# A change to a kernel

A Trainium2 kernel in raw Bass. Each change is traced through the code before it is run; then its result is given, and at the end why.

## The inputs

From the reference program:

~~~python
kernel_name = 'mk_early_fusion_d1_tok_img768_r4_543e65'
~~~

The reference program's inputs, by name, type and shape:

~~~text
x: float32 [32, 3, 224, 224]
txt: float32 [32, 77, 192]
L0_tok_w: float32 [192, 768]
L0_tok_b: float32 [192]
L0_tok_cls_token: float32 [1, 1, 192]
L0_tok_pos_embedding: float32 [1, 730, 192]
L0_attn_qkv_w: float32 [576, 192]
L0_attn_qkv_b: float32 [576]
L0_attn_qkv_B: float32 [576, 192]
L0_attn_proj_w: float32 [192, 192]
L0_attn_proj_b: float32 [192]
L0_attn_proj_B: float32 [192, 192]
L0_ffn_slot_params: float32 [192, 8, 4]
L0_ffn_scale: float32 []
L0_ffn_W_down: float32 [8, 192, 24]
L0_ffn_b_down: float32 [8, 24]
L0_ffn_W_up: float32 [8, 24, 192]
L0_ffn_b_up: float32 [8, 192]
~~~

## The kernel

This version passes the check below. Parts that the changes do not touch are left out, as marked.

~~~python
from contextlib import ExitStack
import concourse.bass as bass
from concourse import mybir
ALU = mybir.AluOpType
ACT = mybir.ActivationFunctionType
AX = mybir.AxisListType
F32 = mybir.dt.float32
BF16 = mybir.dt.bfloat16
C, IMG, P, S, D = 3, 224, 16, 8, 192
G = (IMG - P) // S + 1
BG = IMG // S
TXT = 77
NH, HD = 12, 16
NEXP, SLOTS, HID = 8, 4, 24
NS = NEXP * SLOTS
N = G * G + 1 + TXT
NT = 7
# ... lines 18 to 23 left out
NP = N + 1
HF = NP // 2
KB = 6
KR = KB * HD
KS = KR + 2
NG = NH // 4
UNITS = NG * NT
TILES = UNITS * 4
# ... lines 32 to 44 stand in the diff
    m_filled=86, m_drained=84, m_chain=2, shift_ready=1,
    c_filled=21, c_drained=21, c_chain=25, ln2_pool=8, x2_ready=1, disp_exp=1, comb_exp=1, diag_ready=1,
    hidden_ready=1, out_written=80,
)
def early_fusion(nc, B, t, scr_parts, scr_shift, out):
    with ExitStack() as ctx:
        def sb(name, shape, dt=F32):
            return ctx.enter_context(nc.sbuf_tensor(name, shape, dt))
        sem = {name: ctx.enter_context(nc.semaphore(name)) for name in PER}
        params_loaded = ctx.enter_context(nc.semaphore("params_loaded"))
# ... lines 55 to 77 left out
        held = sb("held", [1, 8])
# ... lines 79 to 87 left out
        f = sb("f", [96, 2, NP])
        r = sb("r", [96, 2, NP])
        parts = sb("parts", [96, 2, 3, NP], BF16)
# ... lines 91 to 96 stand in the diff
        probs = sb("probs", [TL, 2, 4, NP])
        den = sb("den", [128, NP])
        rec = sb("rec", [128, NP])
        oT = sb("oT", [128, NG, NP])
# ... lines 101 to 128 left out
        y = sb("y", [TL, NT, D])
        ps_s = ctx.enter_context(nc.psum_tensor("ps_s", [128, 2, 2, 512], F32))
# ... lines 131 to 144 stand in the diff
        quads = [(half, ts) for half in range(2) for ts in ((0, 1, 2, 3), (4, 5, 6))]
        block = ctx.enter_context(nc.Block())
        @block.sync
        def _(sp):
            load = lambda dst, src: sp.dma_start(dst, src).then_inc(params_loaded, 16)
            load(w_conv[:], t["w_conv"])
# ... lines 151 to 156 left out
            load(ident[:], t["ident"])
            load(w_p[:], t["w_p"])
            load(slots[:], t["slots"])
            load(scale_c[:], t["slot_scale"].partition_broadcast(96))
            load(w_down[:], t["w_down"])
            load(b_down[:], t["b_down"])
# ... lines 163 to 177 stand in the diff
                sp.dma_start(h[TGL + 1:TL, half, NT - 1, :], src[TX * (NT - 1):]).then_inc(sem["txt_loaded"], 16)
# ... lines 179 to 186 stand in the diff
                for first, dst, which in ((0, Qs, Q_PARTS), (2, Ks, K_PARTS)):
                    src = scr_parts[first:first + 2].rearrange("c (h d) s n -> d (c h) s n", d=HD)
                    for b, part in enumerate(which):
                        sp.dma_start(dst[HD * b:HD * b + HD, half], src[:, 4 * g:4 * g + 4, part])\
                            .then_inc(sem[signal], 16)
            def load_shift(g, half):
                sp.dma_start(Qs[KR:KS, half], scr_shift[:, 4 * g:4 * g + 4])\
                    .then_inc(sem[f"shift_loaded_{g}"], 16)
# ... lines 195 to 212 stand in the diff
                put(dst[0:1], y[TGL:TGL + 1, NT - 1])
# ... lines 214 to 216 left out
            sp.wait_ge(setup_done, 1)
            for half in range(2):
# ... lines 219 to 225 stand in the diff
                    load_txt(i + 1, 1 - parity)
# ... lines 227 to 246 stand in the diff
                step(2 * j + 1, True, True, True, 1)
# ... lines 248 to 252 left out
            sp.wait_ge(sem["out_written"], PER["out_written"] * B)
        @block.tensor
        def _(pe):
# ... lines 256 to 265 stand in the diff
                        o = bank[0:g * G, n * D:n * D + D]
                        for q, (dr, dc) in enumerate(((0, 0), (0, 1), (1, 0), (1, 1))):
                            last = mm(o, xa[:, dc, G * (r0 + dr):G * (r0 + dr + g)], w_conv[:, q],
                                      start=(q == 0), stop=False, skip_group_check=True)
                        for dr in range(2):
                            last = mm(o, xb[:, G * (r0 + dr):G * (r0 + dr + g)], w_conv[:, 4 + dr],
                                      start=False, stop=(dr == 1), skip_group_check=True)
# ... lines 273 to 279 stand in the diff
                                                   xn[0:rows(tile), tile, 96 * hf:96 * hf + 96],
                                                   ident[0:rows(tile), 0:rows(tile)])
                    last.then_inc(sem["a_filled"], 1)
                elif k < 16:
                    c, hf = divmod(k - 8, 2)
                    for kk in range(2):
# ... lines 286 to 293 stand in the diff
                                      w_v[0:kp, kk], start=(kk == 0), stop=(kk == 1), skip_group_check=True)
# ... lines 295 to 311 stand in the diff
                                                   x2[0:rows(tile), tile, 96 * hf:96 * hf + 96],
                                                   ident[0:rows(tile), 0:rows(tile)])
                elif k < 10:
                    hf = k - 8
                    for kk in range(2):
                        last = mm(bank[0:NS, 0:HF], slots[:, kk], x2T[:, kk, hf * HF:hf * HF + HF],
                                  start=(kk == 0), stop=(kk == 1))
                elif k == 10:
                    for tile in range(NT):
                        for kk in range(2):
# ... lines 322 to 333 stand in the diff
                elif k == 14:
                    for hf in range(2):
                        for tile in range(NT):
                            m = rows(tile)
                            last = mm(bank[0:96, hf * NS:hf * NS + NS], x2[0:m, tile, 96 * hf:96 * hf + 96],
                                      disp[0:m, tile], start=(tile == 0), stop=(tile == NT - 1), skip_group_check=True)
                elif k == 15:
                    for m in range(2):
                        for kk in range(2):
# ... lines 343 to 349 stand in the diff
                    for n, tile in enumerate(pairs[k - 17]):
                        last = mm(bank[0:TL, n * D:n * D + D], cT[:, TS * tile:TS * tile + TL], yt[:],
                                  start=True, stop=True, skip_group_check=True)
                last.then_inc(sem["c_filled"], 1)
            def scores(b, unit, heads, half):
# ... lines 355 to 364 stand in the diff
                    last.then_inc(sem["s_filled"], 1)
# ... lines 366 to 376 stand in the diff
                                  probs[0:m, (half + unit) % 2, j, hf * HF:hf * HF + HF],
# ... lines 378 to 402 stand in the diff
                    last.then_inc(sem["m_filled"], 1)
            def step(i, prep, att, fin, parity):
                if att:
                    scores(i, 0, range(4), parity)
                for s in range(UNITS):
                    if att and s + 1 < UNITS:
                        scores(i, s + 1, (0, 1), parity)
                    if fin and c_at[s]:
# ... lines 411 to 424 stand in the diff
            with pe.Fori(0, (B - 2) // 2) as j:
# ... lines 426 to 430 left out
        def _(act):
            def exps(b, unit, half):
                g, tile = divmod(unit, NT)
# ... lines 434 to 454 stand in the diff
            def step(i, prep, att, fin, parity):
                if att:
                    exps(i, 0, parity)
# ... lines 458 to 470 stand in the diff
            act.preload_act_table_set("natural_log_exp_and_others")
# ... lines 472 to 480 left out
        def _(dve):
# ... lines 482 to 490 left out
            V.memset(x2T[:, :, N:NP], 0.0)
            V.memset(Ks[KR:KS].rearrange("p a t d -> p (a t d)"), 1.0)
            V.memset(v[:, :, :, :, HD:HD + 1].rearrange("p a t g d -> p (a t g) d"), 1.0)
            V.memset(ps_o[:], 0.0)
            V.memset(neg[:], 0.0)
# ... lines 496 to 502 stand in the diff
            link(V.tensor_tensor(sq[:], slots[:], slots[:], ALU.mult))
            link(V.tensor_reduce(nrm[:], sq[:].rearrange("p k (e s) -> p k s e", e=NEXP), axis=AX.X, op=ALU.add))
# ... lines 505 to 507 left out
            link(V.tensor_scalar(nrm[:], nrm[:], scale_c[:], None, ALU.mult))
            for kk in range(2):
                last = V.tensor_tensor(slots[:, kk].rearrange("p (e s) -> p e s", e=NEXP),
                                       slots[:, kk].rearrange("p (e s) -> p e s", e=NEXP),
                                       nrm[:, kk].unsqueeze(1).to_broadcast([96, NEXP, SLOTS]), ALU.mult)
            last.then_inc(setup_done, 1)
# ... lines 514 to 524 stand in the diff
                    hf, tiles = quads[k - 4]
                    c0 = TS * tiles[0]
                    c1 = TS * tiles[-1] + rows(tiles[-1])
                    V.tensor_copy(xnT[0:96, hf, c0:c1], ps_a[0:96, 0:c1 - c0]).then_inc(sem["a_drained"], 1)
# ... lines 529 to 552 stand in the diff
                last.then_inc(sem[chain], 1)
            def normalise(dst, src, agg, factor, ready):
                for tile in range(NT):
                    last = V.tensor_scalar(dst[:, tile], src[:, tile], agg[:, tile, 0:1], factor[:, tile:tile + 1],
                                           ALU.subtract, ALU.mult)
                last.then_inc(sem[ready], 1)
# ... lines 559 to 589 stand in the diff
            step_count = [0]
# ... lines 591 to 599 stand in the diff
                    drained(V.tensor_tensor(h2[:, t0:t0 + n], ps_c[0:TL, 0:n * D].rearrange("p (t d) -> p t d", d=D),
                                            h[:, half, t0:t0 + n], ALU.add))
                elif k < 8:
                    hf, tiles = quads[k - 4]
                    c0 = TS * tiles[0]
                    c1 = TS * tiles[-1] + rows(tiles[-1])
                    drained(V.tensor_copy(x2T[:, hf, c0:c1], ps_c[0:96, 0:c1 - c0]))
                elif k < 10:
# ... lines 608 to 614 stand in the diff
                    chain(V.tensor_reduce(cmax[:], logits, axis=AX.X, op=ALU.max), c)
                    drained(V.tensor_tensor(lc[:], logits, cmax[:].unsqueeze(2).to_broadcast([TL, NT, NS]),
                                            ALU.subtract))
                elif k == 11:
                    drained(V.tensor_copy(disp[:].rearrange("p t s -> p (t s)"), ps_c[0:TL, 0:NT * NS]))
                elif k < 14:
# ... lines 621 to 624 left out
                elif k == 14:
                    drained(V.tensor_copy(xt[:].rearrange("p a s -> p (a s)"), ps_c[0:96, 0:2 * NS]))
# ... lines 627 to 648 stand in the diff
                chain(V.tensor_scalar(uc[:], u[:], 0.5 ** 0.5, ERF_MAX, ALU.mult, ALU.min), c)
                chain(V.tensor_scalar(uc[:], uc[:], -ERF_MAX, None, ALU.max), c)
                chain(V.tensor_tensor(u2[:], uc[:], uc[:], ALU.mult), c)
                chain(V.tensor_scalar(pn[:], u2[:], ERF_NUM[0], None, ALU.mult), c)
                for coef in ERF_NUM[1:-1]:
                    chain(V.scalar_tensor_tensor(pn[:], pn[:], coef, u2[:], ALU.add, ALU.mult), c)
# ... lines 655 to 659 left out
                chain(V.reciprocal(pd[:], pd[:]), c)
                chain(V.tensor_tensor(pn[:], pn[:], pd[:], ALU.mult), c)
                chain(V.scalar_tensor_tensor(pn[:], pn[:], 1.0, u[:], ALU.add, ALU.mult), c)
                V.scalar_tensor_tensor(hm[:], pn[:], 0.5, mask[:], ALU.mult, ALU.mult).then_inc(sem["hidden_ready"], 1)
            def step(i, prep, att, fin, parity):
                step_count[0] = 0
# ... lines 666 to 679 stand in the diff
                            carry(1)
                            for tile in range(NT):
                                last = V.bn_aggr(mv2[:, tile], st2[:, tile])
# ... lines 683 to 695 stand in the diff
                    if fin:
                        for k in c_at[s][1:]:
                            finish(i - 1, k, 1 - parity)
# ... lines 699 to 705 stand in the diff
                step(2 * j + 1, True, True, True, 1)
# ... lines 707 to 710 left out
        def _(pool):
            G_ = nc.gpsimd
            pool.wait_ge(setup_dve, 3)
# ... lines 714 to 722 stand in the diff
                    lambda: G_.tensor_tensor(ve2[:, 0:NT], mv2[:, :, 1], const[0:TL, 3, 0:NT], ALU.add),
                    lambda: G_.tensor_tensor(rstd2[:, 0:NT], ve2[:, 0:NT], const[0:TL, 0, 0:NT], ALU.pow),
                    lambda: G_.tensor_tensor(nr2[:, 0:NT], mv2[:, :, 1], const[0:TL, 5, 0:NT], ALU.mult),
                    lambda: G_.tensor_tensor(nr2[:, 0:NT], nr2[:, 0:NT], const[0:TL, 1, 0:NT], ALU.pow),
                    lambda: G_.tensor_tensor(nr2[:, 0:NT], nr2[:, 0:NT], rstd2[:, 0:NT], ALU.mult),
                    lambda: G_.tensor_tensor(nr2[:, 0:NT], nr2[:, 0:NT], const[0:TL, 4, 0:NT], ALU.add),
# ... lines 729 to 742 stand in the diff
                if fin:
                    layernorm2(i - 1)
                if prep:
# ... lines 746 to 755 left out
def kernel(**inputs):
    import numpy as np
# ... lines 758 to 764 stand in the diff
    w = inp["L0_tok_w"].reshape(D, C, 2, S, 2, S).transpose(2, 4, 1, 3, 5, 0).reshape(2, 2, C * S * S, D)
    w_conv = np.stack([w[0, 0, :128], w[0, 1, :128], w[1, 0, :128], w[1, 1, :128],
                       np.concatenate([w[0, 0, 128:], w[0, 1, 128:]]),
                       np.concatenate([w[1, 0, 128:], w[1, 1, 128:]])], axis=1)
# ... lines 769 to 782 left out
    arrays = {
# ... lines 784 to 786 left out
        "cls": np.concatenate([inp["L0_tok_cls_token"].reshape(1, 1, D), position[:1][None]], axis=1),
        "slots": halves(inp["L0_ffn_slot_params"].reshape(D, NS)),
        "slot_scale": inp["L0_ffn_scale"].reshape(1),
        "w_down": halves(inp["L0_ffn_W_down"].transpose(1, 0, 2).reshape(D, D)),
# ... lines 791 to 796 stand in the diff
    arrays = {f"in_{k}": np.ascontiguousarray(v) for k, v in arrays.items()}
    nc = bacc.Bacc("TRN2", target_bir_lowering=False, num_devices=1)
    nc.disable_value_cache = True
    t = {k[3:]: nc.dram_tensor(k, v.shape, mybir.dt.from_np(v.dtype), kind="ExternalInput").ap()
         for k, v in arrays.items()}
    scr_parts = nc.dram_tensor("scr_parts", [4, 96, 3, NP], BF16, kind="Internal").ap()
    scr_shift = nc.dram_tensor("scr_shift", [2, NH, NP], BF16, kind="Internal").ap()
# ... lines 804 to 807 left out
~~~

## The check

Each version is built for the chip and then run in the instruction-level simulator with its race detector on. The run must end, and the outputs must be finite and agree with the reference within bounds. A version can fail by a data race, a semaphore race, a deadlock, NaN or inf, wrong values, a read of memory that it has not written, or a refusal by the build. The simulator fills memory that was never written with NaN and refuses most reads of bytes that still belong to an earlier tile. The race detector takes semaphore waits and drains, with what follows from them, as order. Queue order serves between TensorE's matmuls and transposes, except in the row-tile case below; on another engine it does not order a compute instruction's write after an earlier compute instruction's read, whatever the distance. It also counts as data races, when nothing orders them, two engines on one PSUM bank and 32-partition quadrant, reads included; two matmuls from different row tiles of one tiling mode into one bank and quadrant; and two Pool instructions in which different Q7 cores both read or both write the same 16 partitions, the cores being counted from each operand's start partition. A wait on an engine's compute instruction covers its earlier compute instructions. Most reads of SBUF or PSUM bytes last written under another tensor's name are refused, padding included.

## Change 1, to the kernel above

~~~diff
--- before.py
+++ after.py
@@ -32,13 +32,14 @@
 Q_PARTS = (0, 0, 1, 1, 0, 2)
 K_PARTS = (0, 1, 0, 1, 2, 0)
 LN_EPS, L2_EPS = 1e-5, 1e-6
+LIMIT = 36.0
 ERF_NUM = (0.00022905065861350646, 0.0034082910107109506, 0.050955695062380861, 0.18520832239976145,
            1.128379143519084)
 ERF_DEN = (-1.1791602954361697e-7, 0.000023547966471313185, 0.0010179625278914885, 0.014070470171167667,
            0.11098505178285362, 0.49746925110067538, 1.0)
 ERF_MAX = 3.7439211627767994
 PER = dict(
-    x_loaded=48, txt_loaded=32, a_filled=20, a_drained=20, a_chain=2, ln1_pool=2, xn_ready=1,
+    x_loaded=48, txt_loaded=32, a_filled=21, a_drained=21, a_chain=2, bound_chain=3, flag_ready=1, flag_seen=3, ln1_pool=2, xn_ready=1,
     hi_ready=8, r_ready=8, mid_ready=4, parts_ready=4, parts_written_0=32, parts_written_1=32,
     group_loaded_0=192, group_loaded_1=192, group_loaded_2=192, m_loaded=384, shift_written=16,
     shift_loaded_0=16, shift_loaded_1=16, shift_loaded_2=16, s_filled=84, exp_done=84, pv_done=21, o_bcast=3, o_guess=6, o_chain=6, o_ready=3,
@@ -91,6 +92,11 @@
         Qs = sb("Qs", [KS, 2, 4, NP], BF16)
         Ks = sb("Ks", [KS, 2, 4, NP], BF16)
         v = sb("v", [TL, 2, NT, NH, HD + 1])
+        top = sb("top", [96, 4, 2])
+        bound = sb("bound", [96, 2])
+        most = sb("most", [1, 1])
+        flag = sb("flag", [1, 2], mybir.dt.int32)
+        head_rows = sb("head_rows_sb", [96, 6])
         mx = sb("mx", [TL, NT, NH])
         neg = sb("neg", [NH, NP])
         shift = sb("shift", [NH, 2, NP], BF16)
@@ -131,14 +137,14 @@
         ps_o = ctx.enter_context(nc.psum_tensor("ps_o", [128, 2, 512], F32))
         ps_a = ctx.enter_context(nc.psum_tensor("ps_a", [128, 512], F32))
         ps_c = ctx.enter_context(nc.psum_tensor("ps_c", [128, 512], F32))
-        def wait(eng, name, image, count):
+        def upto(name, image, count):
             value = image * PER[name] + count
-            if not isinstance(value, int) or value > 0:
-                eng.wait_ge(sem[name], value)
+            return max(value, 0) if isinstance(value, int) else value
         def rows(tile):
             return TL if tile == NT - 1 else TS
-        a_slot = [0, 1, 2, 3] + [5, 6, 7, 8] + list(range(9, 17)) + [17, 18, 19, 20]
-        a_at = {slot: k for k, slot in enumerate(a_slot)}
+        a_slot = [0, 1, 2, 3] + [5, 6, 7, 8] + list(range(9, 17)) + [17, 17, 18, 19, 20]
+        a_at = {slot: [k for k, at in enumerate(a_slot) if at == slot] for slot in range(UNITS)}
+        v_fill = {16: 0, 18: 1, 19: 2, 20: 3}
         c_slot = [0, 1, 2, 3] + [5, 6, 7, 8] + [9, 10, 10, 12, 12, 13, 14, 15, 16] + [17, 18, 19, 20]
         c_at = {slot: [k for k, at in enumerate(c_slot) if at == slot] for slot in range(UNITS)}
         pairs = [(0, 1), (2, 3), (4, 5), (6,)]
@@ -163,15 +169,16 @@
             load(w_up[:], t["w_up"])
             load(b_up[:], t["b_up"])
             load(mask[:], t["expert_mask"])
+            load(head_rows[:], t["head_rows"])
             def load_x(a):
-                wait(sp, "a_filled", a - 1, 4)
+                sp.wait_ge(sem["a_filled"], upto("a_filled", a - 1, 4))
                 src = t["x"][bass.ds(a, 1)].rearrange("a s p n -> p (a s) n")
                 sp.dma_start(xa[:], src[0:128]).then_inc(sem["x_loaded"], 16)
                 sp.dma_start(xb[0:64], src[128:192, 0]).then_inc(sem["x_loaded"], 16)
                 sp.dma_start(xb[64:128], src[128:192, 1]).then_inc(sem["x_loaded"], 16)
             def load_txt(a, half):
                 if not isinstance(a, int) or a >= 2:
-                    wait(sp, "c_drained", a - 2, 4)
+                    sp.wait_ge(sem["c_drained"], upto("c_drained", a - 2, 4))
                 src = t["txt"][bass.ds(a, 1)].rearrange("a n d -> (a n) d")
                 sp.dma_start(h[TG:TS, half, 0:NT - 1, :],
                              src[0:TX * (NT - 1)].rearrange("(t r) d -> r t d", r=TX)).then_inc(sem["txt_loaded"], 16)
@@ -179,8 +186,8 @@
             def write_parts(a):
                 for c in range(4):
                     if c == 0:
-                        wait(sp, "group_loaded_2", a, 0)
-                    wait(sp, "parts_ready", a, c + 1)
+                        sp.wait_ge(sem["group_loaded_2"], upto("group_loaded_2", a, 0))
+                    sp.wait_ge(sem["parts_ready"], upto("parts_ready", a, c + 1))
                     sp.dma_start(scr_parts[c], parts[:, c % 2])\
                         .then_inc(sem[f"parts_written_{c % 2}"], 16)
             def load_group(g, half, signal):
@@ -195,18 +202,18 @@
             def load_for_maxima(a, half):
                 for g in (1, 2):
                     if g == 1:
-                        wait(sp, "s_filled", a, 0)
+                        sp.wait_ge(sem["s_filled"], upto("s_filled", a, 0))
                     else:
-                        wait(sp, "m_filled", a, 56)
+                        sp.wait_ge(sem["m_filled"], upto("m_filled", a, 56))
                     load_group(g, half, "m_loaded")
             def send_shift(a, half):
-                wait(sp, "shift_ready", a, 1)
+                sp.wait_ge(sem["shift_ready"], upto("shift_ready", a, 1))
                 sp.dma_start(scr_shift.rearrange("s h n -> h s n"), shift[:]).then_inc(sem["shift_written"], 16)
-                wait(sp, "shift_written", a, 16)
+                sp.wait_ge(sem["shift_written"], upto("shift_written", a, 16))
                 load_shift(0, half)
             def store(c):
                 dst = out[bass.ds(c, 1)].rearrange("a n d -> (a n) d")
-                wait(sp, "c_drained", c, 21)
+                sp.wait_ge(sem["c_drained"], upto("c_drained", c, 21))
                 put = lambda d, s: sp.dma_start(d, s).then_inc(sem["out_written"], 16)
                 put(dst[1:1 + TG * (NT - 1)].rearrange("(t p) d -> p t d", p=TG), y[0:TG, 0:NT - 1])
                 put(dst[1 + TG * (NT - 1):1 + G * G], y[0:TGL, NT - 1])
@@ -219,7 +226,9 @@
                 sp.dma_start(h[TGL:TGL + 1, half, NT - 1, :], cls[0:1, 0, :]).then_inc(cls_placed, 16)
             def step(i, prep, att, fin, parity, ahead=True):
                 if att:
-                    wait(sp, "m_filled", i, 84)
+                    sp.wait_ge(sem["s_filled"], upto("s_filled", i, 0))
+                    sp.wait_ge(sem["m_filled"], upto("m_filled", i, 84))
+                    sp.wait_ge(sem["shift_written"], upto("shift_written", i, 16))
                     load_group(1, 1 - parity, "group_loaded_1")
                     load_shift(1, 1 - parity)
                 if prep:
@@ -227,20 +236,27 @@
                     if ahead:
                         load_x(i + 2)
                 if att:
-                    wait(sp, "s_filled", i, 28)
+                    sp.wait_ge(sem["s_filled"], upto("s_filled", i, 28))
                     load_group(2, parity, "group_loaded_2")
                     load_shift(2, parity)
                 if prep:
                     write_parts(i + 1)
-                    wait(sp, "s_filled", i, 56)
+                    sp.wait_ge(sem["s_filled"], upto("s_filled", i, 56))
                     for c in range(2):
-                        wait(sp, f"parts_written_{c}", i + 1, 32)
+                        sp.wait_ge(sem[f"parts_written_{c}"], upto(f"parts_written_{c}", i + 1, 32))
                     load_group(0, 1 - parity, "group_loaded_0")
+                if prep:
+                    sp.wait_ge(sem["flag_ready"], upto("flag_ready", i + 1, 1))
+                    sp.sem_inc(sem["flag_seen"], 1)
+                    with sp.If(sp.value_load(flag[0:1, 1 - parity:2 - parity]) > 0):
+                        load_for_maxima(i + 1, parity)
+                        send_shift(i + 1, 1 - parity)
+                    with sp.Else():
+                        sp.sem_inc(sem["m_loaded"], PER["m_loaded"])
+                        sp.dma_start(scr_shift, t["no_shift"]).then_inc(sem["shift_written"], 16)
+                        sp.dma_start(Qs[KR:KS, 1 - parity], t["no_shift"][:, 0:4]).then_inc(sem["shift_loaded_0"], 16)
                 if fin:
                     store(i - 1)
-                if prep:
-                    load_for_maxima(i + 1, parity)
-                    send_shift(i + 1, 1 - parity)
             step(-1, True, False, False, 1)
             step(0, True, True, False, 0)
             with sp.Fori(0, (B - 2) // 2 - 1) as j:
@@ -256,10 +272,10 @@
             mm = nc.tensor.matmul
             def prepare(a, k, half):
                 bank = ps_a
-                wait(pe, "a_drained", a, k)
+                pe.wait_ge(sem["a_drained"], upto("a_drained", a, k))
                 if k < 4:
                     if k == 0:
-                        wait(pe, "x_loaded", a, 48)
+                        pe.wait_ge(sem["x_loaded"], upto("x_loaded", a, 48))
                     for n, tile in enumerate(pairs[k]):
                         g = 3 if tile == NT - 1 else GR
                         r0 = GR * tile
@@ -273,7 +289,7 @@
                     last.then_inc(sem["a_filled"], 1)
                 elif k < 8:
                     if k == 4:
-                        wait(pe, "xn_ready", a, 1)
+                        pe.wait_ge(sem["xn_ready"], upto("xn_ready", a, 1))
                     hf, tiles = quads[k - 4]
                     for n, tile in enumerate(tiles):
                         last = nc.tensor.transpose(bank[0:96, n * TS:n * TS + rows(tile)],
@@ -286,8 +302,14 @@
                         last = mm(bank[0:96, 0:HF], w_qk[:, kk, 96 * c:96 * c + 96], xnT[0:96, kk, hf * HF:hf * HF + HF],
                                   start=(kk == 0), stop=(kk == 1))
                     last.then_inc(sem["a_filled"], 1)
+                elif k == 17:
+                    pe.wait_ge(sem["bound_chain"], upto("bound_chain", a, 3))
+                    for c in range(2):
+                        last = mm(bank[0:1, 6 * c:6 * c + 6], bound[:, c:c + 1], head_rows[:], start=True, stop=True,
+                                  skip_group_check=True)
+                    last.then_inc(sem["a_filled"], 1)
                 else:
-                    for n, tile in enumerate(pairs[k - 16]):
+                    for n, tile in enumerate(pairs[v_fill[k]]):
                         for kk in range(2):
                             kp = 96 + kk
                             last = mm(bank[0:TL, n * D:n * D + D], xnT[0:kp, kk, TS * tile:TS * tile + TL],
@@ -295,17 +317,17 @@
                     last.then_inc(sem["a_filled"], 1)
             def finish(c, k):
                 bank = ps_c
-                wait(pe, "c_drained", c, k)
+                pe.wait_ge(sem["c_drained"], upto("c_drained", c, k))
                 if k < 4:
                     if k == 0:
-                        wait(pe, "o_ready", c, 3)
+                        pe.wait_ge(sem["o_ready"], upto("o_ready", c, 3))
                     for n, tile in enumerate(pairs[k]):
                         for g in range(NG):
                             last = mm(bank[0:TL, n * D:n * D + D], oT[:, g, TS * tile:TS * tile + TL], w_p[:, g],
                                       start=(g == 0), stop=(g == NG - 1), skip_group_check=True)
                 elif k < 8:
                     if k == 4:
-                        wait(pe, "x2_ready", c, 1)
+                        pe.wait_ge(sem["x2_ready"], upto("x2_ready", c, 1))
                     hf, tiles = quads[k - 4]
                     for n, tile in enumerate(tiles):
                         last = nc.tensor.transpose(bank[0:96, n * TS:n * TS + rows(tile)],
@@ -322,12 +344,12 @@
                             last = mm(bank[0:TL, tile * NS:tile * NS + NS], x2T[:, kk, TS * tile:TS * tile + TL],
                                       slots[:, kk], start=(kk == 0), stop=(kk == 1), skip_group_check=True)
                 elif k == 11:
-                    wait(pe, "diag_ready", c, 1)
+                    pe.wait_ge(sem["diag_ready"], upto("diag_ready", c, 1))
                     for tile in range(NT):
                         last = mm(bank[0:TL, tile * NS:tile * NS + NS], lT[:, TS * tile:TS * tile + TL], diag[:],
                                   start=True, stop=True, skip_group_check=True)
                 elif k < 14:
-                    wait(pe, "comb_exp", c, 1)
+                    pe.wait_ge(sem["comb_exp"], upto("comb_exp", c, 1))
                     for n, tile in enumerate(quads[k - 12][1]):
                         last = nc.tensor.transpose(bank[0:NS, n * TS:n * TS + rows(tile)], lc[0:rows(tile), tile],
                                                    ident[0:rows(tile), 0:rows(tile)])
@@ -343,7 +365,7 @@
                             last = mm(bank[0:96, m * NS:m * NS + NS], w_down[:, kk, 96 * m:96 * m + 96], xt[:, kk],
                                       start=(kk == 0), stop=(kk == 1), skip_group_check=True)
                 elif k == 16:
-                    wait(pe, "hidden_ready", c, 1)
+                    pe.wait_ge(sem["hidden_ready"], upto("hidden_ready", c, 1))
                     for m in range(2):
                         last = mm(bank[0:NS, 0:D], hm[:, m], w_up[:, m], start=(m == 0), stop=(m == 1))
                 else:
@@ -355,10 +377,10 @@
                 g, tile = divmod(unit, NT)
                 for j in heads:
                     n = 4 * unit + j
-                    wait(pe, "exp_done", b, n - 1)
+                    pe.wait_ge(sem["exp_done"], upto("exp_done", b, n - 1))
                     if tile == 0 and j == 0:
-                        wait(pe, f"group_loaded_{g}", b, 192)
-                        wait(pe, f"shift_loaded_{g}", b, 16)
+                        pe.wait_ge(sem[f"group_loaded_{g}"], upto(f"group_loaded_{g}", b, 192))
+                        pe.wait_ge(sem[f"shift_loaded_{g}"], upto(f"shift_loaded_{g}", b, 16))
                     for hf in range(2):
                         last = mm(ps_s[0:rows(tile), n % 2, hf, 0:HF], Ks[:, (half + g) % 2, j, TS * tile:TS * tile + rows(tile)],
                                   Qs[:, (half + g) % 2, j, hf * HF:hf * HF + HF], start=True, stop=True)
@@ -366,11 +388,11 @@
             def weigh(b, unit, half):
                 g, tile = divmod(unit, NT)
                 m = rows(tile)
-                wait(pe, "exp_done", b, 4 * unit + 4)
+                pe.wait_ge(sem["exp_done"], upto("exp_done", b, 4 * unit + 4))
                 if unit == 0:
-                    wait(pe, "a_drained", b, 20)
+                    pe.wait_ge(sem["a_drained"], upto("a_drained", b, 21))
                 if tile == 0:
-                    wait(pe, "o_ready", b, g)
+                    pe.wait_ge(sem["o_ready"], upto("o_ready", b, g))
                 for hf in range(2):
                     for j in range(4):
                         last = mm(ps_o[32 * j:32 * j + HD + 1, hf, 0:HF], v[0:m, half, tile, 4 * g + j],
@@ -378,25 +400,25 @@
                                   start=(tile == 0), stop=(tile == NT - 1), tile_position=(0, 32 * j))
                 last.then_inc(sem["pv_done"], 1)
             def maxima(a, half):
-                wait(pe, "group_loaded_0", a, 192)
+                pe.wait_ge(sem["group_loaded_0"], upto("group_loaded_0", a, 192))
                 for head in range(NH):
                     g, j = divmod(head, 4)
                     if j == 0 and g:
-                        wait(pe, "m_loaded", a, 192 * g)
+                        pe.wait_ge(sem["m_loaded"], upto("m_loaded", a, 192 * g))
                     at = half if g == 0 else 1 - half
                     for tile in range(NT):
                         n = head * NT + tile
                         if n >= 2:
-                            wait(pe, "m_drained", a, n - 1)
+                            pe.wait_ge(sem["m_drained"], upto("m_drained", a, n - 1))
                         else:
-                            wait(pe, "exp_done", a - 1, 84)
+                            pe.wait_ge(sem["exp_done"], upto("exp_done", a - 1, 84))
                         for hf in range(2):
                             lo = hf * (HF - 1)
                             last = mm(ps_s[0:TL, n % 2, hf, 0:HF], Qs[0:KR, at, j, TS * tile:TS * tile + TL],
                                       Ks[0:KR, at, j, lo:lo + HF], start=True, stop=True)
                         last.then_inc(sem["m_filled"], 1)
                 for n, tiles in enumerate(((0, 1, 2, 3), (4, 5, 6))):
-                    wait(pe, "m_drained", a, 84)
+                    pe.wait_ge(sem["m_drained"], upto("m_drained", a, 84))
                     for q, tile in enumerate(tiles):
                         last = nc.tensor.transpose(ps_s[0:NH, 0, n, q * TS:q * TS + rows(tile)],
                                                    mx[0:rows(tile), tile], ident[0:rows(tile), 0:rows(tile)])
@@ -411,14 +433,20 @@
                         finish(i - 1, c_at[s][0])
                     if att and s + 1 < UNITS:
                         scores(i, s + 1, (2, 3), parity)
-                    if prep and s in a_at:
-                        prepare(i + 1, a_at[s], 1 - parity)
+                    if prep:
+                        for k in a_at[s]:
+                            prepare(i + 1, k, 1 - parity)
                     if att:
                         weigh(i, s, parity)
                     if fin and len(c_at[s]) > 1:
                         finish(i - 1, c_at[s][1])
                 if prep:
-                    maxima(i + 1, 1 - parity)
+                    pe.wait_ge(sem["flag_ready"], upto("flag_ready", i + 1, 1))
+                    pe.sem_inc(sem["flag_seen"], 1)
+                    with pe.If(pe.value_load(flag[0:1, 1 - parity:2 - parity]) > 0):
+                        maxima(i + 1, 1 - parity)
+                    with pe.Else():
+                        pe.sem_inc(sem["m_filled"], PER["m_filled"])
             pe.wait_ge(setup_done, 1)
             step(-1, True, False, False, 1)
             step(0, True, True, False, 0)
@@ -434,21 +462,21 @@
                 m = rows(tile)
                 for j in range(4):
                     n = 4 * unit + j
-                    wait(act, "s_filled", b, n + 1)
+                    act.wait_ge(sem["s_filled"], upto("s_filled", b, n + 1))
                     if j == 0:
-                        wait(act, "pv_done", b, unit - 1)
+                        act.wait_ge(sem["pv_done"], upto("pv_done", b, unit - 1))
                     nc.scalar.activation(probs[0:m, (half + unit) % 2, j].rearrange("p (a n) -> p a n", a=2),
                                          ps_s[0:m, n % 2, :, 0:HF], ACT.Exp).then_inc(sem["exp_done"], 1)
             def guess(b, g):
-                wait(act, "o_bcast", b, g + 1)
+                act.wait_ge(sem["o_bcast"], upto("o_bcast", b, g + 1))
                 nc.scalar.activation(rec[:], den[:], ACT.Ln).then_inc(sem["o_guess"], 1)
-                wait(act, "o_guess", b, 2 * g + 1)
+                act.wait_ge(sem["o_guess"], upto("o_guess", b, 2 * g + 1))
                 nc.scalar.activation(rec[:], rec[:], ACT.Exp, scale=-1.0).then_inc(sem["o_guess"], 1)
             def copy_qk(a, k):
                 c, hf = divmod(k - 8, 2)
-                wait(act, "a_filled", a, k + 1)
+                act.wait_ge(sem["a_filled"], upto("a_filled", a, k + 1))
                 if hf == 0:
-                    wait(act, "r_ready", a, 2 * (c - 1))
+                    act.wait_ge(sem["r_ready"], upto("r_ready", a, 2 * (c - 1)))
                 nc.scalar.activation(f[:, c % 2, hf * HF:hf * HF + HF], ps_a[0:96, 0:HF], ACT.Identity,
                                      bias=b_qk[:, c:c + 1], scale=HD ** -0.5 if c < 2 else 1.0)\
                     .then_inc(sem["a_drained"], 1)
@@ -458,13 +486,13 @@
                 for s in range(UNITS):
                     if att and s + 1 < UNITS:
                         exps(i, s + 1, parity)
-                    if prep and 8 <= a_at.get(s, 0) < 16:
-                        copy_qk(i + 1, a_at[s])
+                    if prep and 9 <= s < 17:
+                        copy_qk(i + 1, a_at[s][0])
                     if fin and s == 10:
-                        wait(act, "c_chain", i - 1, 3)
+                        act.wait_ge(sem["c_chain"], upto("c_chain", i - 1, 3))
                         nc.scalar.activation(lT[:, 0:N], lT[:, 0:N], ACT.Exp, bias=nmax[:], accum_out=dsum[:])\
                             .then_inc(sem["disp_exp"], 1)
-                        wait(act, "c_drained", i - 1, 11)
+                        act.wait_ge(sem["c_drained"], upto("c_drained", i - 1, 11))
                         nc.scalar.activation(lc[:], lc[:], ACT.Exp).then_inc(sem["comb_exp"], 1)
                     if att and s % NT == NT - 1:
                         guess(i, s // NT)
@@ -496,7 +524,7 @@
             for n, value in enumerate((-0.5, 0.5, -1.0, LN_EPS, L2_EPS, float(D), 0.0)):
                 last = V.memset(const[:, n], value)
             link(last)
-            dve.wait_ge(params_loaded, 16 * 16)
+            dve.wait_ge(params_loaded, 17 * 16)
             V.tensor_tensor(pos[:], pos[:], tokb[:].unsqueeze(1).to_broadcast([TG, NT, D]), ALU.add)
             V.tensor_tensor(cls[:, 0], cls[:, 0], cls[:, 1], ALU.add)
             V.tensor_scalar(b_qk[:, 0:2], b_qk[:, 0:2], HD ** -0.5, None, ALU.mult)
@@ -514,11 +542,11 @@
             dve.wait_ge(cls_placed, 32)
             def prepare(a, k, half):
                 if not 8 <= k < 16:
-                    wait(dve, "a_filled", a, k + 1)
+                    dve.wait_ge(sem["a_filled"], upto("a_filled", a, k + 1))
                 if k < 4:
                     n, t0 = len(pairs[k]), pairs[k][0]
                     m = TG if n == 2 else TGL
-                    wait(dve, "c_drained", a - 2, k + 1)
+                    dve.wait_ge(sem["c_drained"], upto("c_drained", a - 2, k + 1))
                     V.tensor_tensor(h[0:m, half, t0:t0 + n], ps_a[0:m, 0:n * D].rearrange("p (t d) -> p t d", d=D),
                                     pos[0:m, t0:t0 + n], ALU.add).then_inc(sem["a_drained"], 1)
                 elif k < 8:
@@ -529,24 +557,38 @@
                 elif k < 16:
                     c, hf = divmod(k - 8, 2)
                     cols = slice(hf * HF, hf * HF + HF)
-                    wait(dve, "a_drained", a, k + 1)
-                    wait(dve, f"parts_written_{c % 2}", a, 16 * (c // 2))
+                    dve.wait_ge(sem["a_drained"], upto("a_drained", a, k + 1))
+                    dve.wait_ge(sem[f"parts_written_{c % 2}"], upto(f"parts_written_{c % 2}", a, 16 * (c // 2)))
                     V.tensor_copy(parts[:, c % 2, 0, cols], f[:, c % 2, cols]).then_inc(sem["hi_ready"], 1)
-                    wait(dve, "hi_ready", a, k - 7)
+                    dve.wait_ge(sem["hi_ready"], upto("hi_ready", a, k - 7))
                     V.tensor_tensor(r[:, c % 2, cols], f[:, c % 2, cols], parts[:, c % 2, 0, cols], ALU.subtract)\
                         .then_inc(sem["r_ready"], 1)
+                    V.tensor_reduce(top[:, c, hf:hf + 1], f[:, c % 2, cols], axis=AX.X, op=ALU.max,
+                                    apply_absolute_value=True)
+                elif k == 17:
+                    V.tensor_reduce(most[:], ps_a[0:1, 0:12], axis=AX.X, op=ALU.max).then_inc(sem["a_drained"], 1)
+                    dve.wait_ge(sem["a_drained"], upto("a_drained", a, 18))
+                    dve.wait_ge(sem["flag_seen"], upto("flag_seen", a - 1, 0))
+                    V.tensor_scalar(flag[0:1, half:half + 1], most[:], LIMIT, None, ALU.is_gt)\
+                        .then_inc(sem["flag_ready"], 1)
                 else:
-                    n, t0 = len(pairs[k - 16]), pairs[k - 16][0]
+                    n, t0 = len(pairs[v_fill[k]]), pairs[v_fill[k]][0]
                     V.tensor_copy(v[:, half, t0:t0 + n, :, 0:HD],
                                   ps_a[0:TL, 0:n * D].rearrange("p (t g d) -> p t g d", g=NH, d=HD))\
                         .then_inc(sem["a_drained"], 1)
+            def bounds(a):
+                V.memset(held[:, 3:4], 0.0).then_inc(sem["bound_chain"], 1)
+                dve.wait_ge(sem["bound_chain"], upto("bound_chain", a, 1))
+                V.tensor_tensor(top[:, :, 0], top[:, :, 0], top[:, :, 1], ALU.max).then_inc(sem["bound_chain"], 1)
+                dve.wait_ge(sem["bound_chain"], upto("bound_chain", a, 2))
+                V.tensor_tensor(bound[:], top[:, 0:2, 0], top[:, 2:4, 0], ALU.mult).then_inc(sem["bound_chain"], 1)
             def carry(n):
                 V.memset(held[:, n:n + 1], 0.0)
             def stats(src, into, agg, chain, image):
                 for tile in range(NT):
                     last = V.bn_stats(into[:, tile], src[:, tile])
                 last.then_inc(sem[chain], 1)
-                wait(dve, chain, image, 1)
+                dve.wait_ge(sem[chain], upto(chain, image, 1))
                 carry(0)
                 for tile in range(NT):
                     last = V.bn_aggr(agg[:, tile], into[:, tile])
@@ -559,31 +601,31 @@
             def maxima(a):
                 for n in range(TILES):
                     head, tile = divmod(n, NT)
-                    wait(dve, "m_filled", a, n + 1)
+                    dve.wait_ge(sem["m_filled"], upto("m_filled", a, n + 1))
                     V.tensor_reduce(mx[:, tile, head:head + 1], ps_s[0:TL, n % 2, :, 0:HF], axis=AX.XY, op=ALU.max)\
                         .then_inc(sem["m_drained"], 1)
-                wait(dve, "shift_written", a, 0)
-                wait(dve, "m_filled", a, 86)
+                dve.wait_ge(sem["shift_written"], upto("shift_written", a, 0))
+                dve.wait_ge(sem["m_filled"], upto("m_filled", a, 86))
                 V.tensor_scalar(neg[:, 0:4 * TS], ps_s[0:NH, 0, 0, 0:4 * TS], -1.0, None, ALU.mult)
                 V.tensor_scalar(neg[:, 4 * TS:N], ps_s[0:NH, 0, 1, 0:N - 4 * TS], -1.0, None, ALU.mult)\
                     .then_inc(sem["m_chain"], 1)
-                wait(dve, "m_chain", a, 1)
+                dve.wait_ge(sem["m_chain"], upto("m_chain", a, 1))
                 V.tensor_copy(shift[:, 0], neg[:]).then_inc(sem["m_chain"], 1)
-                wait(dve, "m_chain", a, 2)
+                dve.wait_ge(sem["m_chain"], upto("m_chain", a, 2))
                 V.tensor_tensor(shift[:, 1], neg[:], shift[:, 0], ALU.subtract).then_inc(sem["shift_ready"], 1)
             def divide(b, g):
-                wait(dve, "pv_done", b, NT * (g + 1))
-                wait(dve, "c_filled", b - 1, 4)
-                wait(dve, "o_ready", b, g)
+                dve.wait_ge(sem["pv_done"], upto("pv_done", b, NT * (g + 1)))
+                dve.wait_ge(sem["c_filled"], upto("c_filled", b - 1, 4))
+                dve.wait_ge(sem["o_ready"], upto("o_ready", b, g))
                 carry(2)
                 V.stream_shuffle(den[:].rearrange("p (a n) -> p a n", a=2), ps_o[:, :, 0:HF], [HD] * 32)\
                     .then_inc(sem["o_bcast"], 1)
-                wait(dve, "o_guess", b, 2 * g + 2)
+                dve.wait_ge(sem["o_guess"], upto("o_guess", b, 2 * g + 2))
                 V.tensor_tensor(den[:], den[:], rec[:], ALU.mult).then_inc(sem["o_chain"], 1)
-                wait(dve, "o_chain", b, 2 * g + 1)
+                dve.wait_ge(sem["o_chain"], upto("o_chain", b, 2 * g + 1))
                 V.scalar_tensor_tensor(den[:], den[:], 2.0, rec[:], ALU.subtract, ALU.mult)\
                     .then_inc(sem["o_chain"], 1)
-                wait(dve, "o_chain", b, 2 * g + 2)
+                dve.wait_ge(sem["o_chain"], upto("o_chain", b, 2 * g + 2))
                 V.scalar_tensor_tensor(oT[:, g].rearrange("p (a n) -> p a n", a=2), ps_o[:, :, 0:HF], -1.0,
                                        den[:].rearrange("p (a n) -> p a n", a=2), ALU.mult, ALU.mult)\
                     .then_inc(sem["o_ready"], 1)
@@ -591,9 +633,9 @@
             def chain(ins, c):
                 step_count[0] += 1
                 ins.then_inc(sem["c_chain"], 1)
-                wait(dve, "c_chain", c, step_count[0])
+                dve.wait_ge(sem["c_chain"], upto("c_chain", c, step_count[0]))
             def finish(c, k, half):
-                wait(dve, "c_filled", c, k + 1)
+                dve.wait_ge(sem["c_filled"], upto("c_filled", c, k + 1))
                 drained = lambda ins: ins.then_inc(sem["c_drained"], 1)
                 if k < 4:
                     n, t0 = len(pairs[k]), pairs[k][0]
@@ -608,7 +650,7 @@
                     c0, c1 = (0, HF) if k == 8 else (HF, N)
                     drained(V.tensor_copy(lT[:, c0:c1], ps_c[0:NS, 0:c1 - c0]))
                     if k == 9:
-                        wait(dve, "c_drained", c, 10)
+                        dve.wait_ge(sem["c_drained"], upto("c_drained", c, 10))
                         chain(V.tensor_reduce(nmax[:], lT[:, 0:N], axis=AX.X, op=ALU.max, negate=True), c)
                 elif k == 10:
                     logits = ps_c[0:TL, 0:NT * NS].rearrange("p (t s) -> p t s", s=NS)
@@ -627,22 +669,22 @@
                 elif k == 15:
                     drained(V.tensor_tensor(u[:], ps_c[0:96, 0:2 * NS].rearrange("p (a s) -> p a s", s=NS),
                                             b_down[:].unsqueeze(2).to_broadcast([96, 2, NS]), ALU.add))
-                    wait(dve, "c_drained", c, 16)
+                    dve.wait_ge(sem["c_drained"], upto("c_drained", c, 16))
                     gelu(c)
                 elif k == 16:
                     drained(V.tensor_tensor(yt[:], ps_c[0:NS, 0:D], b_up[:], ALU.add))
                 else:
                     if k == 17:
-                        wait(dve, "out_written", c, 0)
+                        dve.wait_ge(sem["out_written"], upto("out_written", c, 0))
                     for n, tile in enumerate(pairs[k - 17]):
                         last = V.scalar_tensor_tensor(y[:, tile], ps_c[0:TL, n * D:n * D + D], crec[:, tile:tile + 1],
                                                       h2[:, tile], ALU.mult, ALU.add)
                     drained(last)
             def weights(c):
-                wait(dve, "disp_exp", c, 1)
+                dve.wait_ge(sem["disp_exp"], upto("disp_exp", c, 1))
                 chain(V.reciprocal(drec[:], dsum[:]), c)
                 V.tensor_scalar(diag[:], ident[0:NS, 0:NS], drec[:], None, ALU.mult).then_inc(sem["diag_ready"], 1)
-                wait(dve, "comb_exp", c, 1)
+                dve.wait_ge(sem["comb_exp"], upto("comb_exp", c, 1))
                 chain(V.tensor_reduce(csum[:], lc[:], axis=AX.X, op=ALU.add), c)
                 chain(V.reciprocal(crec[:], csum[:]), c)
             def gelu(c):
@@ -666,14 +708,14 @@
                 for s in range(UNITS):
                     if fin:
                         if s == 4:
-                            wait(dve, "ln2_pool", i - 1, 8)
+                            dve.wait_ge(sem["ln2_pool"], upto("ln2_pool", i - 1, 8))
                             normalise(x2, h2, mv2, sc2, "x2_ready")
                         if s == 11:
                             weights(i - 1)
                         for k in c_at[s][:1]:
                             finish(i - 1, k, 1 - parity)
                         if s == 3:
-                            wait(dve, "c_drained", i - 1, 4)
+                            dve.wait_ge(sem["c_drained"], upto("c_drained", i - 1, 4))
                             for tile in range(NT):
                                 last = V.bn_stats(st2[:, tile], h2[:, tile])
                             chain(last, i - 1)
@@ -683,13 +725,15 @@
                             chain(last, i - 1)
                     if prep:
                         if s == 4:
-                            wait(dve, "ln1_pool", i + 1, 2)
+                            dve.wait_ge(sem["ln1_pool"], upto("ln1_pool", i + 1, 2))
                             normalise(xn, h[:, 1 - parity], mv, rstd, "xn_ready")
-                        if s in a_at:
-                            prepare(i + 1, a_at[s], 1 - parity)
+                        for k in a_at[s]:
+                            prepare(i + 1, k, 1 - parity)
+                        if s == 16:
+                            bounds(i + 1)
                         if s == 3:
-                            wait(dve, "a_drained", i + 1, 4)
-                            wait(dve, "txt_loaded", i + 1, 32)
+                            dve.wait_ge(sem["a_drained"], upto("a_drained", i + 1, 4))
+                            dve.wait_ge(sem["txt_loaded"], upto("txt_loaded", i + 1, 32))
                             stats(h[:, 1 - parity], st, mv, "a_chain", i + 1)
                     if att and s % NT == NT - 1:
                         divide(i, s // NT)
@@ -699,7 +743,14 @@
                 if fin:
                     assert step_count[0] == PER["c_chain"], step_count
                 if prep:
-                    maxima(i + 1)
+                    dve.wait_ge(sem["flag_ready"], upto("flag_ready", i + 1, 1))
+                    dve.sem_inc(sem["flag_seen"], 1)
+                    with dve.If(dve.value_load(flag[0:1, 1 - parity:2 - parity]) > 0):
+                        maxima(i + 1)
+                    with dve.Else():
+                        dve.sem_inc(sem["m_drained"], PER["m_drained"])
+                        dve.sem_inc(sem["m_chain"], PER["m_chain"])
+                        dve.sem_inc(sem["shift_ready"], PER["shift_ready"])
             step(-1, True, False, False, 1)
             step(0, True, True, False, 0)
             with dve.Fori(0, (B - 2) // 2) as j:
@@ -714,9 +765,9 @@
             G_.tensor_tensor(nrm[:].rearrange("p a s -> p (a s)"), nrm[:].rearrange("p a s -> p (a s)"),
                              const[0:96, 1, 0:2 * SLOTS], ALU.pow).then_inc(setup_pool, 1)
             def layernorm1(a):
-                wait(pool, "a_chain", a, 2)
+                pool.wait_ge(sem["a_chain"], upto("a_chain", a, 2))
                 G_.tensor_tensor(ve[:, 0:NT], mv[:, :, 1], const[0:TL, 3, 0:NT], ALU.add).then_inc(sem["ln1_pool"], 1)
-                wait(pool, "ln1_pool", a, 1)
+                pool.wait_ge(sem["ln1_pool"], upto("ln1_pool", a, 1))
                 G_.tensor_tensor(rstd[:, 0:NT], ve[:, 0:NT], const[0:TL, 0, 0:NT], ALU.pow).then_inc(sem["ln1_pool"], 1)
             def layernorm2(c):
                 ops = [
@@ -729,14 +780,14 @@
                     lambda: G_.tensor_tensor(nr2[:, 0:NT], nr2[:, 0:NT], const[0:TL, 2, 0:NT], ALU.pow),
                     lambda: G_.tensor_tensor(sc2[:, 0:NT], rstd2[:, 0:NT], nr2[:, 0:NT], ALU.mult),
                 ]
-                wait(pool, "c_chain", c, 2)
+                pool.wait_ge(sem["c_chain"], upto("c_chain", c, 2))
                 for n, op in enumerate(ops):
-                    wait(pool, "ln2_pool", c, n)
+                    pool.wait_ge(sem["ln2_pool"], upto("ln2_pool", c, n))
                     op().then_inc(sem["ln2_pool"], 1)
             def split(a, c):
-                wait(pool, "r_ready", a, 2 * c + 2)
+                pool.wait_ge(sem["r_ready"], upto("r_ready", a, 2 * c + 2))
                 G_.tensor_tensor(parts[:, c % 2, 1], r[:, c % 2], const[0:96, 6, 0:1].to_broadcast([96, NP]), ALU.add).then_inc(sem["mid_ready"], 1)
-                wait(pool, "mid_ready", a, c + 1)
+                pool.wait_ge(sem["mid_ready"], upto("mid_ready", a, c + 1))
                 G_.tensor_tensor(parts[:, c % 2, 2], r[:, c % 2], parts[:, c % 2, 1], ALU.subtract)\
                     .then_inc(sem["parts_ready"], 1)
             def step(i, prep, att, fin, parity):
@@ -758,7 +809,7 @@
     import concourse.bacc as bacc
     from concourse.bass_utils import run_bass_kernel_spmd
     inp = {k: np.asarray(v) for k, v in inputs.items()}
-    f32 = np.float32
+    f32, bf16 = np.float32, mybir.dt.np(BF16)
     B = inp["x"].shape[0]
     blocks = inp["x"].reshape(B, C, BG, S, BG, S).transpose(0, 1, 3, 5, 2, 4).reshape(B, C * S * S, BG, BG)
     x = np.stack([blocks[..., :G], blocks[..., 1:]], axis=1).reshape(B, 2, C * S * S, BG * G)
@@ -791,6 +842,7 @@
         "b_down": inp["L0_ffn_b_down"].reshape(2, 96).T,
         "w_up": halves(inp["L0_ffn_W_up"].reshape(D, D)),
         "b_up": np.repeat(inp["L0_ffn_b_up"], SLOTS, axis=0),
+        "head_rows": np.repeat(np.eye(6, dtype=f32), HD, axis=0), "no_shift": np.zeros((2, NH, NP), bf16),
         "ident": np.eye(128, dtype=f32),
         "expert_mask": halves((expert[:, None] == np.arange(NS)[None] // SLOTS).astype(f32)),
     }
~~~

### Trace

1. The diff in order.
 - Constants: `LIMIT = 36.0`; `a_filled`, `a_drained` go from 20 to 21; new `bound_chain=3`, `flag_ready=1`, `flag_seen=3`.
 - SBUF: `top` [96,4,2], `bound` [96,2], `most` [1,1], `flag` [1,2] int32, `head_rows_sb` [96,6].
 - `wait` becomes `wait_ge` with `upto`, clamped at 0. `a_slot` gains a second entry at slot 17; `a_at` holds lists; `v_fill` maps the v fills.
 - SP: one more parameter load; extra waits at the start of a step; an If/Else on `flag`, with `no_shift` as the Else source for `scr_shift` and `Qs[KR:KS]`.
 - PE: fill 17 into `ps_a[0:1, 0:12]`; `weigh` waits for 21; `maxima` under If, `m_filled` bumped by 86 in Else.
 - ACT: `copy_qk` is selected by `9 <= s < 17`.
 - DVE: a reduction of `f` into `top`, `bounds`, the flag, `maxima` under If, three bumps in Else; the parameter wait becomes 17*16.
 - Pool: wait spelling only. Host: `head_rows`, `no_shift`, `bf16`.

2. Fill indices. `a_slot` gives k=0..3 at slots 0..3, k=4..7 at 5..8, k=8..15 at 9..16, k=16 and 17 at 17, and 18, 19, 20 at their own slots. `v_fill` sends 16, 18, 19, 20 to pairs 0..3. Increments of `a_drained` are 8 by DVE, 8 by ACT, then 1, 1 and 3 by DVE: 21. `a_filled` is also 21. `9 <= s < 17` picks k=8..15, one each. These counts close.

3. Does slot 17 deadlock? PE fills k=16 after `a_drained` 16, then for k=17 waits for `a_drained` 17 and `bound_chain` 3. DVE runs `bounds` at s=16, after fill 15, then drains k=16 at s=17 and only afterwards waits for `a_filled` 18. At s=17 both engines take `finish` k=17 first. The cycle does not exist.

4. Bound arithmetic. `top[:, 0:2, 0]` holds maxima of |q| and `top[:, 2:4, 0]` of |k|. Their product summed over 16 rows by `head_rows` (6 blocks of 16 rows) bounds each head's score. Two `start=True` matmuls write disjoint columns of one bank. The Trainium skill's PSUM page says `first_mm` clears bits and not data, so columns 0..5 survive the second. `most` reads only the 12 written columns. Both operands are written: `head_rows` by the seventeenth load, `bound` before `bound_chain` 3.

5. Ordering of `top` inside `bounds`: the memset of `held[:, 3:4]` carries `bound_chain` 1 and follows the last reduction, so the wait covers the reductions. The next two instructions are chained by 2 and 3. For the next image, PE's wait for 3 and DVE's wait for `a_filled` 18 put the old reads before new writes. Closed.

6. Does the added read of `f` keep ACT off? The writer is
 `nc.scalar.activation(f[:, c % 2, hf * HF:hf * HF + HF], ps_a[0:96, 0:HF], ...)`,
 guarded by `a_filled` k+1 and, only when `hf == 0`, by `r_ready` at `2 * (c - 1)`. DVE's order for each k is: copy with `hi_ready`, wait, subtract with `r_ready`, then the new `V.tensor_reduce(top[:, c, hf:hf + 1], f[:, c % 2, cols], ...)` with no increment. The reduction therefore reads `f` after the increment that releases it.

7. The first step, `step(-1, True, False, False, 1)`, a=0:
 - k=8 (c=0, hf=0): DVE subtract gives `r_ready` 1, then reduces `f[:, 0, 0:HF]`.
 - k=9 (c=0, hf=1): subtract gives `r_ready` 2, then reduces `f[:, 0, HF:NP]`.
 - k=10, 11 use `f[:, 1]`, reaching `r_ready` 3 and 4.
 - k=12 (c=2, hf=0): ACT waits for `r_ready` 2 and writes `f[:, 0, 0:HF]`. The k=8 reduction precedes the k=9 subtract on DVE, so that wait covers it.
 - k=13 (c=2, hf=1): ACT writes `f[:, 0, HF:NP]`, the bytes of the k=9 reduction. ACT has waited for `r_ready` 2 only, and that increment precedes the k=9 reduction.

8. Could another path supply the order for k=13? ACT waits for `a_filled` 14. PE's fill 13 waits for `a_drained` 13, whose increments 9..13 come from ACT itself; 1..8 come from DVE before k=8. In this step PE has no `scores`, `weigh` or `finish`, and ACT has no `exps` or `guess`. PE's next DVE-fed waits are fills 17 and later. Pool and SP feed neither PE nor ACT here after the k=9 reduction. The first increment following that reduction is `hi_ready` 3, awaited by DVE alone; `r_ready` 3 or 4 is first needed by ACT at k=14. Nothing orders the k=9 read before the k=13 write.

9. The same happens with k=11 and k=15: ACT at k=14 waits for `r_ready` 4, issued by the k=11 subtract, and the k=11 reduction of `f[:, 1, HF:NP]` comes after it. The architecture page of the Trainium skill says engines run in parallel and synchronise only by semaphores, so likely timing gives no order.

10. The flag. `sem_inc(flag_seen)` stands ahead of `value_load`, so it does not prove the read. Is the write of image a's flag ordered after image a-2's reads? PE, before fill 17 of image a, has passed units whose `group_loaded_2` came from SP in step a-1, after SP's earlier read. PE and DVE passed their own reads at the end of step a-3, and DVE's `a_filled` 18 wait closes the cycle through PE. For the same reason all three increments of each earlier image precede the `flag_seen` wait, so no other mix can meet it.

11. SP's Else branch. `scr_shift` is overwritten while image i's group 2 shift load might be reading it? PE waits for `shift_loaded_2` at s=13 and fills k=17 at s=17; `flag_ready` follows, and SP waits for it. `Qs[KR:KS, 1 - parity]` last held group 1, freed by `s_filled` 56. The next step waits for `shift_written` before `load_shift(1)`. Ordered.

12. Skipped maxima. `scores` n=0 of image b waits for `exp_done` 84b-1, which covers n=82 on the same `ps_s` slot; n=1 waits for 84b. With maxima taken, `shift_loaded_0` follows DVE's last `ps_s` read. The Else bumps equal the If totals: 86, 84, 2, 1, 384.

13. Weighing: the decisive fault is the unguarded reduction of `f[:, 0, HF:NP]` at k=9 against ACT's overwrite at k=13, certain to be unordered on every schedule and already present in `step(-1)`, before any flag branch. The k=11/k=15 pair is the second. The flag, shift and count questions closed. The forecast is a data race on `f` between VectorE and ScalarE.

Verdict before the run: it fails with a data race (chance of passing: 5 in 100).

### Result

The version failed with a data race.

~~~text
RaceCondition: Single-core race (core 0)
WRITE(f) without proper synchronization with prior op READ(f) which is DVE instruction #61, but this WRITE is only synchronized with DVE instructions through #60.
Prior Instruction I-12002 : DVE TensorReduce out=[dt.float32@top_set+1:[[8, 96], [1, 1]]] in=[dt.float32@f_set+404:[[1616, 96], [1, 404]]] op=AluOpType.max axis=AxisListType.X apply_absolute_value=True 
Current Instruction I-9028 : ACT Activation wait:S[a_filled]>=14 out=[dt.float32@f_set+404:[[1616, 96], [1, 404]]] in=[dt.float32@ps_a_set:[[512, 96], [1, 404]], dt.float32@b_qk_sb_set+2:[[4, 96], [1, 1]], 1, 0] func=ActivationFunctionType.Identity  update:S[a_drained]++1
~~~

## Trying a fix

Step 7 found this fault: DVE #61 is the k=9 reduction at `f_set+404`, and ACT's k=13 write, waiting for `a_filled` 14, is ordered only through #60, the subtract. Step 9 gives its twin. The reduction must precede the `r_ready` increment that releases those bytes.

~~~diff
--- before.py
+++ after.py
@@ -561,9 +561,9 @@
                     dve.wait_ge(sem[f"parts_written_{c % 2}"], upto(f"parts_written_{c % 2}", a, 16 * (c // 2)))
                     V.tensor_copy(parts[:, c % 2, 0, cols], f[:, c % 2, cols]).then_inc(sem["hi_ready"], 1)
+                    V.tensor_reduce(top[:, c, hf:hf + 1], f[:, c % 2, cols], axis=AX.X, op=ALU.max,
+                                    apply_absolute_value=True)
                     dve.wait_ge(sem["hi_ready"], upto("hi_ready", a, k - 7))
                     V.tensor_tensor(r[:, c % 2, cols], f[:, c % 2, cols], parts[:, c % 2, 0, cols], ALU.subtract)\
                         .then_inc(sem["r_ready"], 1)
-                    V.tensor_reduce(top[:, c, hf:hf + 1], f[:, c % 2, cols], axis=AX.X, op=ALU.max,
-                                    apply_absolute_value=True)
                 elif k == 17:
                     V.tensor_reduce(most[:], ps_a[0:1, 0:12], axis=AX.X, op=ALU.max).then_inc(sem["a_drained"], 1)
~~~

Each `r_ready` increment now follows the reduction of the same half, so ACT's waits for 2 and 4, and those carried into the next image, cover every read of `f`. The reduction still follows the `a_drained` wait and precedes `bounds`, and no count changes. The remaining risk is a fault hidden until now in the flag branches or semaphore bumps, which the first race kept from running. Their printed orders close, so a pass is likely. Chance of passing: 80 in 100.

The patched version passed the check.

The run confirms, under the checker, that the moved reduction closes the race, and the same edit mends the k=11/k=15 twin. It does not show which flag branch ran, and the patched version was not run on a chip. The patch cures the fault and keeps the whole change. The subtract, and with it Pool's `split`, now comes after the reduction.

## Why change 1 failed

The rule comes from the check: a wait on an engine's compute instruction covers its earlier compute instructions, not later ones. Before the change, DVE's last read of `f` was the subtract that carries the releasing increment.

A chip has the same hazard: the Trainium skill's architecture page says that engines run in parallel and synchronise only through semaphores. A late reduction could read c=2 values into the c=0 maximum and falsify the bound.

The trace in hindsight. The forecast of the trace was right, and by the reported cause: steps 6 to 8 decided it.

The pass of the patched version also supports, under the checker, the closings of steps 3, 5, 10, 11 and 12 for the branches that the test's inputs take; which side of the If was taken is not printed. Step 8 takes ACT's calls of `step`, which are left out, to match the printed ones of PE and DVE; the message bears the finding out.

To carry over. When a change adds a read of a recycled buffer, find the increment that frees the buffer for its writer and check that it covers the new read: where a compute instruction carries the increment, a compute read on the same engine must be issued no later than that instruction. Otherwise another wait or an explicit drain, with what follows from them, must order the read before the write. Do this also for the later halves of the buffer, where the writer takes no fresh wait.
